# A change to a kernel

A Trainium2 kernel in Tile for eight cores. Each change is traced through the code before it is run; then its result is given, and at the end why.

## The inputs

From the reference program:

~~~python
kernel_name = 'mk_vit_tower_d1_tok_img2048_r4_2ebb69'
~~~

The reference program's inputs, by name, type and shape, before any split over the cores:

~~~text
x: bfloat16 [4, 1, 128, 128]
L0_tok_blocks: bfloat16 [512, 64]
L0_attn_w_qkv: bfloat16 [1536, 512]
L0_attn_w_proj: bfloat16 [512, 512]
L0_attn_b_proj: bfloat16 [512]
L0_ffn_up_weight: bfloat16 [2048, 512]
L0_ffn_down_weight: bfloat16 [512, 2048]
L0_ffn_up_scale: bfloat16 [2048]
L0_ffn_down_scale: bfloat16 [512]
L0_ffn_output_scale: bfloat16 [1]
~~~

## The kernel

This version passes the check below.

~~~python
import concourse.bass as bass
import concourse.tile as tile
from concourse import mybir
from concourse.libnrt import PhysicalAddress, get_dma_mask_from_physical, logical_to_physical_core_id
BF = mybir.dt.bfloat16
F32 = mybir.dt.float32
ALU = mybir.AluOpType
AF = mybir.ActivationFunctionType
AX = mybir.AxisListType
ET = mybir.EngineType
NODE = 128
def input_shard_spec():
    return {
        "x": (("core_a", "hbm"), None, None, None),
        "L0_attn_w_proj": (None, ("core_b", "hbm")),
        "L0_ffn_up_weight": (("core_b", "hbm"), None),
        "L0_ffn_down_weight": (None, ("core_b", "hbm")),
        "L0_ffn_up_scale": ("core_b",),
    }
def phys_of(arm, r):
    lg = arm.logical - arm.logical % 8 + r
    return logical_to_physical_core_id(lg, arm.node_id_4, trn_type="TRN2")
def mask_to(arm, r):
    return get_dma_mask_from_physical(arm.pa.phys, phys_of(arm, r))
def dst(arm, r, ap, sem):
    pa = PhysicalAddress.from_phys(phys_of(arm, r))
    assert pa.rid == arm.pa.rid
    return bass.Dst(ap, rid=pa.rid, pnc=pa.pnc, write_sem=sem.sem)
def send(cc, arm, r, out_ap, in_ap, sem, loc):
    pa = PhysicalAddress.from_phys(phys_of(arm, r))
    assert pa.rid == arm.pa.rid
    cc.remote_dma(out_ap, in_ap, remote_sem=sem, pid=pa.pnc, routing_id=pa.rid, dma_engine_mask=mask_to(arm, r), local_sem=loc)
def n_engines(arm, src, d):
    return bin(get_dma_mask_from_physical(phys_of(arm, src), phys_of(arm, d))).count("1")
def kernel(tc, ins, outs):
    nc = tc.nc
    with tc.sbuf_pool(name="sb", bufs=1) as sb, tc.psum_pool(name="ps", bufs=1) as ps:
        atr = sb.tile([128, 2, 2, 128], BF, name="atr")
        yrecv = sb.tile([128, 512], BF, name="yrecv")
        fin = sb.tile([128, 2, 8, 256], BF, name="fin")
        wpr = sb.tile([128, 4, 513], BF, name="wpr")
        upr = sb.tile([128, 4, 512], BF, name="upr")
        mtq = sb.tile([128, 2, 128], BF, name="mtq")
        dnr = sb.tile([128, 4, 512], BF, name="dnr")
        with tc.manual_schedule():
            with tc.collective(replica_groups=[list(range(8))],
                               shared_outs=[atr[:], yrecv[:], fin[:], wpr[:], upr[:], dnr[:], mtq[:]], sems=11) as cc:
                body(tc, nc, ins, outs, sb, ps, cc, atr, yrecv, fin, wpr, upr, dnr, mtq)
def body(tc, nc, ins, outs, sb, ps, cc, atr, yrecv, fin, wpr, upr, dnr, mtq):
    out = outs[0]
    x = ins["x"]
    blocks = ins["L0_tok_blocks"]
    w_qkv = ins["L0_attn_w_qkv"]
    w_proj = ins["L0_attn_w_proj"]
    b_proj = ins["L0_attn_b_proj"]
    up_w = ins["L0_ffn_up_weight"]
    down_w = ins["L0_ffn_down_weight"]
    up_s = ins["L0_ffn_up_scale"]
    down_s = ins["L0_ffn_down_scale"]
    out_s = ins["L0_ffn_output_scale"]
    mm, tp = nc.tensor.matmul, nc.tensor.transpose
    V, S, G = nc.vector, nc.scalar, nc.gpsimd
    s_at, s_y, s_f, s_wp, s_up, s_dn, s_loc = cc.sems[0:2], (cc.sems[2], cc.sems[9]), cc.sems[3:5], cc.sems[5], cc.sems[6], cc.sems[7], cc.sems[8]
    s_q = cc.sems[10]
    def arms():
        return tc.SwitchCoreId([ET.Pool], n=NODE)
    def trp(dt=BF):
        return ps.tile([128, 1024 if dt is BF else 512], dt, tag="tr", bufs=2, name="tr")
    sm = ps.tile([128, 512], F32, tag="sm", bufs=1, name="sm")
    def mmp():
        return ps.tile([128, 512], F32, tag="mm", bufs=5, name="mm")
    xj = sb.tile([16, 128, 8], BF, name="xj")
    b_nat = sb.tile([128, 4, 64], BF, name="b_nat")
    nc.sync.dma_start(out=b_nat[:], in_=blocks[:, :].rearrange("(c p) k -> p c k", p=128))
    S.dma_start(out=xj[:], in_=x[0, 0, :, :].rearrange("r (j b) -> j r b", b=8))
    pid = nc.sync.partition_id()
    own = nc.sync.snap((pid // 2) % 2)
    w_nat = sb.tile([128, 2, 2, 512], BF, name="w_nat")
    wq_nat = sb.tile([128, 512], BF, name="wq_nat")
    for s, o in ((1, 2), (0, 1)):
        nc.sync.dma_start(
            out=w_nat[:, s, :, :],
            in_=w_qkv[bass.ds(own * 256 + 512 * o, 256), :].rearrange("(b p) n -> p b n", p=128),
        )
    nc.sync.dma_start(out=wq_nat[:], in_=w_qkv[bass.ds(nc.sync.snap(pid % 4) * 128, 128), :])
    sc_rows = sb.tile([128, 128], BF, name="sc_rows")
    V.memset(sc_rows[:], 0.0)
    hb = nc.sync.snap(pid % 2)
    for o, k in ((4, hb), (12, nc.sync.snap(1 - hb))):
        nc.sync.dma_start(out=sc_rows[o:o + 4, :], in_=up_s[bass.ds(k * 512, 512)].rearrange("(r c) -> r c", c=128))
    wp_nat = sb.tile([128, 4, 128], BF, name="wp_nat")
    nc.sync.dma_start(out=wp_nat[:], in_=w_proj[:, :].rearrange("(b p) e -> p b e", p=128))
    up_nat = sb.tile([128, 4, 512], BF, name="up_nat")
    dn_nat = sb.tile([128, 4, 512], BF, name="dn_nat")
    for k in range(2):
        nc.sync.dma_start(out=up_nat[:, 2 * k:2 * k + 2, :], in_=up_w[k * 256:(k + 1) * 256, :].rearrange("(b p) d -> p b d", p=128))
    for k in range(1):
        nc.sync.dma_start(out=dn_nat[:, 2 * k:2 * k + 2, :], in_=down_w[k * 256:(k + 1) * 256, :].rearrange("(b p) h -> p b h", p=128))
    ds_r = sb.tile([128, 512], BF, name="ds_r")
    ds_b = sb.tile([128, 512], BF, name="ds_b")
    eps5 = sb.tile([128, 1], F32, name="eps5")
    V.memset(eps5[:], 1e-5)
    ones = sb.tile([128, 256], BF, name="ones")
    V.memset(ones[:], 1.0)
    warm = sb.tile([128, 1], F32, name="warm")
    S.activation(warm[:], eps5[:], AF.Sqrt)
    wps = mmp()
    def heat(n, w=256):
        for i in range(n):
            mm(wps[0:64, 0:w], lhsT=ones[:, 0:64], rhs=ones[:, 0:w], start=True, stop=True)
    heat(8)
    identx = sb.tile([128, 129], BF, name="identx")
    def heat2(n, w=256):
        for i in range(n):
            mm(wps[64:66, 0:w], lhsT=ones[:, 0:2], rhs=ones[:, 0:w], start=True, stop=True)
    ident = identx[:, 0:128]
    V.memset(identx[:, 128:129], 1.0 / 512.0)
    G.memset(ident, 1.0)
    G.affine_select(out=ident, in_=ident, pattern=[[-1, 128]], compare_op=ALU.is_equal, fill=0.0, base=0, channel_multiplier=1)
    ones_m = sb.tile([128, 2], BF, name="ones_m")
    V.memset(ones_m[:], 1.0 / 512.0)
    uT = sb.tile([128, 256], BF, name="uT")
    V.memset(uT[64:128, :], 0.0)
    V.memset(uT[64:67, :], 1.0)
    bcT = sb.tile([128, 512], BF, name="bcT")
    V.memset(bcT[64:128, :], 0.0)
    c64 = sb.tile([128, 1], BF, name="c64")
    V.memset(c64[:], 1.0 / 64.0)
    usq_h = sb.tile([128, 128], BF, name="usq_h")
    nmh = sb.tile([128, 2], BF, name="nmh")
    V.memset(nmh[64:128, :], 0.0)
    cs_x = sb.tile([128, 1], F32, name="cs")
    V.memset(cs_x[0:64, :], -1.0 / 32.0)
    V.memset(cs_x[64:128, :], 1.0)
    cs = cs_x[0:66, :]
    ones_mm = sb.tile([128, 128], BF, name="ones_mm")
    V.memset(ones_mm[:], 1.0 / 512.0)
    bcN = sb.tile([128, 4, 128], BF, name="bcN")
    V.memset(bcN[:, :, 66:128], 0.0)
    sgn = sb.tile([66, 2], F32, name="sgn")
    V.memset(sgn[64:66, 0:1], -1.0)
    V.memset(sgn[64:65, 0:1], 1.0)
    V.memset(sgn[64:66, 1:2], -1.0)
    V.memset(sgn[64:65, 1:2], 0.0)
    sqn = sb.tile([128, 4, 2], BF, name="sqn")
    mean_f = sb.tile([128, 1], F32, name="mean_f")
    V.memset(mean_f[:], 1.0 / 512.0)
    s1 = sb.tile([128, 2], F32, name="s1")
    v_ext = sb.tile([128, 2, 2, 132], BF, name="v_ext")
    pid_a = S.partition_id()
    own_a = S.snap((pid_a // 2) % 2)
    oth_a = S.snap(1 - own_a)
    rs_b = sb.tile([128, 128], BF, name="rs_b")
    V.memset(rs_b[:], 0.0)
    mrow = sb.tile([128, 1], BF, name="mrow")
    V.memset(mrow[:], 0.0)
    V.memset(mrow[0:4, :], 1.0 / 512.0)
    G.dma_start(out=sc_rows[0:4, :], in_=b_proj[:].rearrange("(r c) -> r c", c=128))
    os_b = sb.tile([128, 1], BF, name="os_b")
    G.dma_start(out=os_b[:], in_=out_s[:].partition_broadcast(128))
    mask = sb.tile([128, 132], BF, name="mask")
    m3 = mask[:, 0:128].rearrange("p (a b) -> p a b", a=4)
    G.memset(mask[:], 1.0)
    G.affine_select(out=m3, in_=m3, pattern=[[-32, 4], [0, 32]], compare_op=ALU.is_ge, fill=0.0, base=0, channel_multiplier=1)
    G.affine_select(out=m3, in_=m3, pattern=[[32, 4], [0, 32]], compare_op=ALU.is_ge, fill=0.0, base=31, channel_multiplier=-1)
    G.tensor_copy(mask[:, 128:132], m3[:, :, 0])
    os_f = sb.tile([128, 1], F32, name="os_f")
    rsum = sb.tile([4, 1], F32, name="rsum")
    bmean = sb.tile([128, 1], F32, name="bmean")
    bpT = sb.tile([128, 4], F32, name="bpT")
    bsq = sb.tile([128, 4, 64], F32, name="bsq")
    sqb = sb.tile([128, 4], F32, name="sqb")
    nm = sb.tile([66, 1], F32, name="nm")
    S.activation(bsq[:], b_nat[:], AF.Square, scale=0.125, accum_out=s1[:, 0:1])
    V.tensor_copy(s1[:, 1:2], s1[:, 0:1])
    V.tensor_reduce(sqb[:], bsq[:], axis=AX.X, op=ALU.add)
    p_b = [mmp(), mmp(), mmp()]
    def pb(c, w=128):
        return p_b[min(c, 2)][:, (c // 3) * 129:(c // 3) * 129 + w]
    for c in range(4):
        mm(pb(c, 129)[0:64, :], lhsT=b_nat[:, c, :], rhs=identx[:], start=True, stop=True)
    nmt = sb.tile([64, 3], F32, name="nmt")
    nmj = sb.tile([64, 4], F32, name="nmj")
    S.activation(nmj[:, 0:2], p_b[2][0:64, 128:258:129], AF.Copy, scale=1.0 / 32.0, accum_out=nmt[:, 2:3])
    for k in range(2):
        S.activation(nmt[:, k:k + 1], p_b[k][0:64, 128:129], AF.Copy, scale=1.0 / 32.0)
    heat(1, 128)
    mm(sm[64:66, 4:5], lhsT=s1[:], rhs=mean_f[:], start=True, stop=True)
    p_m = mmp()
    for c in range(4):
        mm(p_m[:, 0:64], lhsT=ones_mm[:], rhs=b_nat[:, c, :], start=(c == 0), stop=(c == 3))
    bmn = sb.tile([128, 64], F32, name="bmn")
    S.copy(bmn[:], p_m[:, 0:64])
    G.tensor_tensor(bcN[:, :, 0:64], b_nat[:], bmn[:].unsqueeze(1).to_broadcast([128, 4, 64]), op=ALU.subtract)
    heat2(1, 256)
    heat2(1, 128)
    V.tensor_copy(sqn[:, :, 0], sqb[:])
    r_a = sb.tile([66, 1], BF, name="r_a")
    V.tensor_scalar(r_a[64:66, :], sm[64:66, 4:5], sgn[64:66, 0:1], None, op0=ALU.mult)
    V.tensor_tensor(sqn[:, :, 1], sqb[:], sqn[:, :, 0], op=ALU.subtract)
    V.scalar_tensor_tensor(nm[64:66, :], sm[64:66, 4:5], sgn[64:66, 1:2], r_a[64:66, :], op0=ALU.mult, op1=ALU.subtract)
    V.tensor_scalar(nm[0:64, :], nmt[:, 0:1], nmt[:, 1:2], nmt[:, 2:3], op0=ALU.add, op1=ALU.add)
    for c in (2, 3, 0, 1):
        mm(pb(c)[64:66, :], lhsT=sqn[:, c, :], rhs=ident, start=True, stop=True)
    p_u = trp()
    for i in range(8):
        tp(p_u[:, i * 16:(i + 1) * 16], xj[:, i * 16:(i + 1) * 16, :].rearrange("p a b -> p (a b)"), ident[0:16, 0:16])
    V.tensor_scalar(bcT[0:66, 256:512].rearrange("p (c k) -> p c k", c=2), p_b[2][0:66, 0:258].rearrange("p (c k) -> p c k", c=2)[:, :, 0:128],
                    cs, nm[:], op0=ALU.mult, op1=ALU.add)
    S.activation(bcT[0:66, 0:128], p_b[0][0:66, 0:128], AF.Identity, scale=cs, bias=nm[:])
    V.tensor_scalar(bcT[0:66, 128:256], p_b[1][0:66, 0:128], cs, nm[:], op0=ALU.mult, op1=ALU.add)
    uv = uT[0:64, :].rearrange("p (t i k j) -> p t i k j", t=2, k=2, j=16)
    for t, o in ((0, own_a), (1, oth_a)):
        for k in range(2):
            S.copy(uv[:, t, :, k, :], p_u[k * 64:(k + 1) * 64, bass.ds(o * 64, 64)].rearrange("p (i j) -> p i j", j=16))
    wT = sb.tile([128, 4, 512], BF, name="wT")
    wTq = sb.tile([128, 4, 128], BF, name="wTq")
    mtq_o = sb.tile([128, 128], BF, name="mtq_o")
    def w_tp(s, p):
        for b in range(2):
            for c in range(4):
                tp(p[:, c * 256 + b * 128:c * 256 + (b + 1) * 128], w_nat[:, s, b, c * 128:(c + 1) * 128], ident)
        return p
    def w_ev(s, p):
        V.tensor_copy(wT[:, :, s * 256:(s + 1) * 256], p[:].rearrange("p (c o) -> p c o", c=4))
    xcT = sb.tile([128, 4, 256], BF, name="xcT")
    scs = sb.tile([128, 16], F32, name="scs")
    xsq = sb.tile([128, 4, 256], BF, name="xsq")
    sd1 = sb.tile([128, 2], F32, name="sd1")
    rstd1 = sb.tile([128, 2], F32, name="rstd1")
    wp_s = sb.tile([128, 1], F32, name="wp_s")
    wp_c = sb.tile([128, 513], BF, name="wp_c")
    usq = sb.tile([64, 128], F32, name="usq")
    k_sb = sb.tile([128, 2, 256], BF, name="k_sb")
    pv = w_tp(1, trp())
    w_ev(1, pv)
    for k in range(8):
        mm(sm[:, 50:51], lhsT=ones_mm[:], rhs=sqn[:, k // 2, k % 2:k % 2 + 1], start=(k == 0), stop=(k == 7))
    smn = sb.tile([128, 1], F32, name="smn")
    S.copy(smn[:], sm[:, 50:51])
    dsq = sb.tile([128, 4], F32, name="dsq")
    G.tensor_tensor(dsq[:], sqb[:], smn[:].to_broadcast([128, 4]), op=ALU.subtract)
    G.tensor_copy(bcN[:, :, 64], dsq[:])
    G.tensor_tensor(bcN[:, :, 65], dsq[:], bcN[:, :, 64], op=ALU.subtract)
    G.tensor_copy(os_f[:], os_b[:])
    px = [mmp(), mmp()]
    for c in range(4):
        mm(px[c // 2][:, (c % 2) * 256:(c % 2 + 1) * 256], lhsT=bcT[:, c * 128:(c + 1) * 128], rhs=uT[:], start=True, stop=True)
    S.copy(xcT[:, 0:2, :].rearrange("p c t -> p (c t)"), px[0][:])
    V.tensor_copy(xcT[:, 2:4, :].rearrange("p c t -> p (c t)"), px[1][:])
    pq = ps.tile([128, 1024], BF, tag="mm", bufs=5, name="mm")
    for c in range(4):
        tp(pq[:, c * 128:(c + 1) * 128], wq_nat[:, c * 128:(c + 1) * 128], ident)
    mm(sm[:, 8:24], lhsT=sc_rows[:], rhs=ident[:, 0:16], start=True, stop=True)
    S.copy(wTq[:].rearrange("p c o -> p (c o)"), pq[:, 0:512])
    S.activation(xsq[:, 0:2, :], xcT[:, 0:2, :], AF.Square)
    pk = w_tp(0, trp())
    V.tensor_copy(scs[:], sm[:, 8:24])
    w_ev(0, pk)
    def x_mm(p, t, h):
        o = t * 256
        for c in range(4):
            mm(p[:, o:o + 256], lhsT=xcT[:, c, t * 128:(t + 1) * 128], rhs=wT[:, c, h * 256:(h + 1) * 256], start=(c == 0), stop=(c == 3))
    v0, v1 = mmp(), mmp()
    x_mm(v0, 0, 1)
    for b in range(4):
        mm(sm[:, 2:3], lhsT=wp_nat[:, b, :], rhs=ones_m[:, 0:1], start=(b == 0), stop=(b == 3))
    S.activation(xsq[:, 2:4, :], xcT[:, 2:4, :], AF.Square)
    S.activation(wp_s[:], sm[:, 2:3], AF.Copy, scale=-1.0)
    S.activation(wp_c[:, 512:513], sm[:, 2:3], AF.Copy)
    p_mq = mmp()
    for c in range(4):
        mm(p_mq[:, 0:128], lhsT=bcN[:, c, :], rhs=wTq[:, c, :], start=(c == 0), stop=(c == 3))
    V.tensor_scalar(mtq_o[:], p_mq[:, 0:128], cs_x[:], None, op0=ALU.mult)
    p_wp = trp()
    for b in range(4):
        tp(p_wp[:, b * 128:(b + 1) * 128], wp_nat[:, b, :], ident)
    V.memset(dn_nat[:, 2, 0:1], 0.0)
    V.tensor_scalar(wp_c[:, 0:512], p_wp[:, 0:512], wp_s[:], None, op0=ALU.add)
    nc.sync.dma_start(out=dn_nat[:, 2:4, :], in_=down_w[256:512, :].rearrange("(b p) h -> p b h", p=128))
    nc.sync.dma_start(out=ds_r[:], in_=down_s[:].partition_broadcast(128))
    for arm in arms():
        r = arm.logical % 8
        cc.remote_dma_fused([
            bass.RemoteDMATransfer(dma_engine_mask=0xFFFF, srcs=[bass.Src(mtq_o[:])],
                                   dsts=[dst(arm, k, mtq[:, r & 1, :], s_q) for k in (r, r ^ 1)]),
        ], local_sem=s_loc)
    cc.wait_inc(s_q, 32, acquire=[mtq[:]])
    for arm in arms():
        r = arm.logical % 8
        q = r & 3
        base = r & 4
        cc.remote_dma_fused([
            bass.RemoteDMATransfer(dma_engine_mask=0xFFFF, srcs=[bass.Src(wp_c[:])],
                                   dsts=[dst(arm, base + k, wpr[:, q ^ (k & 2), :], s_wp) for k in range(4)]),
        ], local_sem=s_loc)
    cc.wait_inc(s_wp, 64, acquire=[wpr[:]])
    x_mm(v1, 1, 1)
    p_k = [mmp(), mmp()]
    def k_mm(t):
        for c in range(4):
            mm(p_k[t][:, 0:256], lhsT=xcT[:, c, t * 128:(t + 1) * 128], rhs=wT[:, c, 0:256], start=(c == 0), stop=(c == 3))
        S.activation(k_sb[:, t, :], p_k[t][:, 0:256], AF.Relu)
    for t in range(2):
        for c in range(4):
            mm(sm[:, 6 + t:7 + t], lhsT=xsq[:, c, t * 128:(t + 1) * 128], rhs=ones_m[:, 0:1], start=(c == 0), stop=(c == 3))
    var1 = sb.tile([128, 2], F32, name="var1")
    V.tensor_scalar(var1[:], sm[:, 6:8], 1e-5, None, op0=ALU.add)
    S.activation(sd1[:], var1[:], AF.Sqrt)
    r2 = sb.tile([128, 2], F32, name="r2")
    V.reciprocal(r2[:], var1[:])
    V.reciprocal(rstd1[:], sd1[:])
    sd_e = sb.tile([128, 2, 8], BF, name="sd_e")
    V.tensor_scalar(sd_e[:], sd1[:].unsqueeze(2).to_broadcast([128, 2, 8]), 1e-15, None, op0=ALU.mult)
    for g in range(2):
        G.tensor_copy(v_ext[:, :, g, 128:132], rstd1[:].unsqueeze(2).to_broadcast([128, 2, 4]))
    V.tensor_scalar(v_ext[:, 0, :, 0:128], v0[:, 0:256].rearrange("p (g e) -> p g e", g=2), r2[:, 0:1], None, op0=ALU.mult)
    S.activation(v_ext[:, 1, :, 0:128], v1[:, 256:512].rearrange("p (g e) -> p g e", g=2), AF.Copy, scale=r2[:, 1:2])
    k_mm(0)
    k_mm(1)
    G.tensor_scalar(ds_b[:], ds_r[:], os_f[:], None, op0=ALU.mult)
    qT = sb.tile([128, 2, 256], BF, name="qT")
    up_o = sb.tile([128, 4, 512], BF, name="up_o")
    dn_o = sb.tile([128, 4, 512], BF, name="dn_o")
    def up_trans(c, p):
        for j in range(4):
            tp(p[:, j * 128:(j + 1) * 128], up_nat[:, j, c * 128:(c + 1) * 128], ident)
        return c, p
    def up_ev(cp):
        S.activation(up_o[:, cp[0], :], cp[1][:, 0:512], AF.Sign)
    def mm_bf():
        return ps.tile([128, 1024], BF, tag="mm", bufs=5, name="mm")
    def dn_trans(j, p):
        for db in range(4):
            tp(p[:, db * 128:(db + 1) * 128], dn_nat[:, db, j * 128:(j + 1) * 128], ident)
        return j, p
    def dn_ev(jp):
        S.activation(dn_o[:, jp[0], :], jp[1][:, 0:512], AF.Sign)
    def dn_scale(j):
        V.tensor_tensor(dn_o[:, j, :], dn_o[:, j, :], ds_b[:], op=ALU.mult)
    def ffn_send(o, dr, sem):
        for arm in arms():
            r = arm.logical % 8
            send(cc, arm, r ^ 1, dr[:], o[:], sem, s_loc)
        cc.wait_inc(sem, 16, acquire=[dr[:]])
    vk = sb.tile([128, 2, 132], BF, name="vk")
    p_q = mmp()
    for g in range(2):
        mm(p_q[:, g * 256:(g + 1) * 256], lhsT=mtq[:, g, :], rhs=uT[:], start=True, stop=True)
    S.activation(qT[:].rearrange("p g t -> p (g t)"), p_q[:], AF.Relu)
    p_kv = mmp()
    for g in range(2):
        for t in range(2):
            mm(p_kv[:, g * 132:(g + 1) * 132], lhsT=k_sb[:, t, g * 128:(g + 1) * 128], rhs=v_ext[:, t, g, :], start=(t == 0), stop=(t == 1))
    V.tensor_tensor(vk[:], p_kv[:, 0:264].rearrange("p (g e) -> p g e", g=2), mask[:].unsqueeze(1).to_broadcast([128, 2, 132]), op=ALU.mult)
    u0 = up_trans(0, trp())
    u1 = up_trans(1, trp())
    up_ev(u0)
    at = sb.tile([128, 2, 2, 128], BF, name="at")
    for t in (1, 0):
        o = 56 + t * 8
        mm(sm[:, o:o + 8], lhsT=ident, rhs=sd_e[:, t, :], start=True, stop=False)
        for g in range(2):
            mm(sm[:, o + g * 4:o + g * 4 + 4], lhsT=qT[:, g, t * 128:(t + 1) * 128], rhs=vk[:, g, 128:132], start=False, stop=(g == 1))
    rec_f = sb.tile([128, 16], F32, name="rec_f")
    rec = sb.tile([128, 2, 2, 4, 32], BF, name="rec")
    V.reciprocal(rec_f[:], sm[:, 56:72])
    for t in (1, 0):
        V.tensor_copy(rec[:, t, :, :, :].rearrange("p g h e -> p (g h) e"), rec_f[:, t * 8:(t + 1) * 8].unsqueeze(2).to_broadcast([128, 8, 32]))
    u2 = up_trans(2, mm_bf())
    num = {}
    for t in (1, 0):
        p = mmp()
        for g in range(2):
            mm(p[:, g * 128:(g + 1) * 128], lhsT=vk[:, g, 0:128], rhs=qT[:, g, t * 128:(t + 1) * 128], start=True, stop=True)
        num[t] = p
    up_ev(u1)
    at_f = sb.tile([128, 2, 256], F32, name="at_f")
    for t in (1, 0):
        S.copy(at_f[:, t, :], num[t][:, 0:256])
    up_ev(u2)
    for t in (1, 0):
        r_ps = mmp()
        for g in range(2):
            mm(r_ps[:, g * 128:(g + 1) * 128], lhsT=rec[:, t, g, :, :].rearrange("p h e -> p (h e)"), rhs=ident, start=True, stop=True)
        V.tensor_tensor(at[:, t, :, :].rearrange("p c t -> p (c t)"), r_ps[:, 0:256], at_f[:, t, :], op=ALU.mult)
        for arm in arms():
            r = arm.logical % 8
            send(cc, arm, r ^ 2, atr[:, 1 - t, :, :], at[:, t, :, :], s_at[1 - t], s_loc)
    S.activation(usq[:], uT[0:64, 0:128], AF.Square)
    up_ev(up_trans(3, trp()))
    dn_ev(dn_trans(0, trp()))
    dn_ev(dn_trans(1, mm_bf()))
    for t in range(2):
        cc.wait_inc(s_at[t], 16, acquire=[atr[:, t, :, :]])
    V.tensor_reduce(rsum[:], sc_rows[0:4, :], axis=AX.X, op=ALU.add)
    V.tensor_scalar(rs_b[0:4, :], ones[0:4, 0:128], rsum[:], None, op0=ALU.mult)
    V.tensor_copy(usq_h[0:64, :], usq[:])
    V.tensor_tensor(usq_h[64:128, :], usq[:], usq_h[0:64, :], op=ALU.subtract)
    V.tensor_scalar(nmh[0:66, 0:1], nm[:], -1.0, None, op0=ALU.mult)
    V.scalar_tensor_tensor(nmh[0:66, 1:2], nm[:], -1.0, nmh[0:66, 0:1], op0=ALU.mult, op1=ALU.subtract)
    for j in range(2):
        dn_scale(j)
    h1cT = sb.tile([128, 4, 256], BF, name="h1cT")
    ffn_send(up_o, upr, s_up)
    hps = [mmp(), mmp(), mmp()]
    def hreg(d):
        return hps[min(d, 2)][:, (d // 3) * 256:(d // 3 + 1) * 256]
    for t in (1, 0):
        for d in range(4):
            for c in range(2):
                mm(hreg(d)[:, t * 128:(t + 1) * 128], lhsT=wpr[:, c, d * 128:(d + 1) * 128], rhs=at[:, t, c, :],
                   start=(d < 3 and c == 0 and t == 1), stop=False)
    mm(sm[:, 48:49], lhsT=rs_b[:], rhs=mrow[:], start=True, stop=True)
    dn_ev(dn_trans(2, trp()))
    dn_ev(dn_trans(3, trp()))
    V.tensor_copy(bmean[:], sm[:, 48:49])
    V.tensor_scalar(bpT[:], scs[:, 0:4], bmean[:], None, op0=ALU.subtract)
    for d in range(4):
        for c in range(2):
            mm(hreg(d), lhsT=wpr[:, 2 + c, d * 128:(d + 1) * 128], rhs=atr[:, :, c, :], start=False, stop=(c == 1 and d != 2))
    for d in range(4):
        V.scalar_tensor_tensor(h1cT[:, d, :], hreg(d), bpT[:, d:d + 1], xcT[:, d, :], op0=ALU.add, op1=ALU.add)
    for j in range(2, 4):
        dn_scale(j)
    ffn_send(dn_o, dnr, s_dn)
    st2 = sb.tile([128, 6], F32, name="st2")
    mv2 = sb.tile([128, 2], F32, name="mv2")
    sd2 = sb.tile([128, 1], F32, name="sd2")
    rstd2 = sb.tile([128, 1], F32, name="rstd2")
    h1 = sb.tile([128, 512], F32, name="h1")
    hT = sb.tile([128, 8, 256], BF, name="hT")
    def ups(k):
        o = 4 + k if k < 4 else 8 + k
        return scs[:, o:o + 1]
    def up_group(x_):
        for j in range(2):
            p = mmp()
            hj = (x_ % 2) * 2 + j
            for c in range(4):
                w = (up_o if x_ < 2 else upr)[:, c, hj * 128:(hj + 1) * 128]
                mm(p[:, 0:256], lhsT=w, rhs=h1cT[:, c, :], start=(c == 0), stop=(c == 3))
            d = hT[:, 2 * x_ + j, :]
            if j == 0:
                S.activation(d, p[:, 0:256], AF.Relu, scale=ups(2 * x_ + j))
            else:
                V.tensor_scalar(d, p[:, 0:256], ups(2 * x_ + j), 0.0, op0=ALU.mult, op1=ALU.max)
    pu = [mmp(), mmp()]
    for c in range(4):
        for h in range(4):
            mm(pu[h // 2][:, (h % 2) * 256:(h % 2 + 1) * 256], lhsT=up_o[:, c, h * 128:(h + 1) * 128], rhs=h1cT[:, c, :],
               start=(c == 0 and h % 2 == 0), stop=(c == 3 and h % 2 == 1))
    for j in range(2):
        S.activation(hT[:, j, :], pu[0][:, j * 256:(j + 1) * 256], AF.Relu, scale=ups(j))
        V.tensor_scalar(hT[:, 2 + j, :], pu[1][:, j * 256:(j + 1) * 256], ups(2 + j), 0.0, op0=ALU.mult, op1=ALU.max)
    p_h = trp()
    for c in range(4):
        tp(p_h[:, c * 128:(c + 1) * 128], h1cT[:, c, 0:128], ident)
    V.bn_stats(st2[:], p_h[:, 0:512])
    V.bn_aggr(mv2[:], st2[:])
    mt = [(usq_h[:], c64[:]), (uT[:, 0:128], nmh[:, 0:1]), (uT[:, 0:128], nmh[:, 1:2])]
    mt += [(at[:, 0, c, :] if c < 2 else atr[:, 0, c - 2, :], wpr[:, c, 512:513]) for c in range(4)]
    for i, (a, b) in enumerate(mt):
        mm(sm[:, 40:41], lhsT=a, rhs=b, start=(i == 0), stop=(i == len(mt) - 1))
    m_s = sb.tile([128, 1], F32, name="m_s")
    V.tensor_tensor(m_s[:], sm[:, 40:41], bmean[:], op=ALU.add)
    up_group(2)
    up_group(3)
    S.activation(h1[:], p_h[:, 0:512], AF.Identity, bias=m_s[:])
    S.activation(sd2[:], mv2[:, 1:2], AF.Sqrt, bias=eps5[:])
    V.reciprocal(rstd2[:], sd2[:])
    ysend = sb.tile([128, 512], BF, name="ysend")
    fsrc = sb.tile([128, 2, 256], BF, name="fsrc")
    def dw(hb):
        return (dn_o if hb < 4 else dnr)[:, hb % 4, :]
    def dn_mm(t, half, stop):
        p = mmp()
        for hb in range(8):
            mm(p[:, 0:256], lhsT=hT[:, hb, t * 128:(t + 1) * 128], rhs=dw(hb)[:, half * 256:(half + 1) * 256], start=(hb == 0), stop=(stop and hb == 7))
        return p
    for half in range(2):
        cols = slice(half * 256, (half + 1) * 256)
        p = dn_mm(1, half, True)
        S.copy(ysend[:, cols], p[:, 0:256])
        for arm in arms():
            r = arm.logical % 8
            send(cc, arm, r ^ 2, yrecv[:, cols], ysend[:, cols], s_y[half], s_loc)
        cc.wait_inc(s_y[half], 16, acquire=[yrecv[:, cols]])
    for half in range(2):
        cols = slice(half * 256, (half + 1) * 256)
        p = dn_mm(0, half, False)
        mm(p[:, 0:256], lhsT=ident, rhs=yrecv[:, cols], start=False, stop=True)
        V.scalar_tensor_tensor(fsrc[:, half, :], p[:, 0:256], rstd2[:], h1[:, cols], op0=ALU.mult, op1=ALU.add)
        for arm in arms():
            r = arm.logical % 8
            if r:
                send(cc, arm, 0, fin[:, half, (r & 4) | ((r & 1) << 1) | ((r >> 1) & 1), :], fsrc[:, half, :], s_f[half], s_loc)
            else:
                cc.wait_inc(s_f[half], sum(n_engines(arm, q, 0) for q in range(1, 8)), acquire=[fin[:, half, :, :]])
    out_v = out[:, :, :].rearrange("b (t p) d -> p (b t) d", p=128)
    for arm in tc.SwitchCoreId([ET.SP], n=NODE):
        if arm.logical % 8 == 0:
            for half in range(2):
                nc.sync.dma_start(out=out[0, 0:128, half * 256:(half + 1) * 256], in_=fsrc[:, half, :])
    for half in range(2):
        for arm in tc.SwitchCoreId([ET.SP], n=NODE):
            if arm.logical % 8 == 0:
                nc.sync.dma_start(out=out_v[:, 1:8, half * 256:(half + 1) * 256], in_=fin[:, half, 1:8, :])
    for arm in arms():
        r = arm.logical % 8
        cc.wait_inc(s_loc, 16 * 8 + (2 * n_engines(arm, r, 0) if r else 0),
                    acquire_for_writing=[mtq_o[:], wp_c[:], up_o[:], dn_o[:], at[:], ysend[:], fsrc[:]], block_collective=True)
~~~

## The check

Each version is built for the chip and then run in the instruction-level simulator with its race detector on. The run must end, and the outputs must be finite and agree with the reference within bounds. A version can fail by a data race, a semaphore race, a deadlock, NaN or inf, wrong values, a read of memory that it has not written, or a refusal by the build. The simulator fills memory that was never written with NaN and refuses most reads of bytes that still belong to an earlier tile. Tile gives a tile its slot at its first write; tiles of one tag take their slots in the order in which the code first writes them, while other ready work may be reordered; a deadlock over slots is found when the kernel is built.

## Change 1, to the kernel above

~~~diff
--- before.py
+++ after.py
@@ -166,6 +166,7 @@
     G.tensor_copy(mask[:, 128:132], m3[:, :, 0])
     os_f = sb.tile([128, 1], F32, name="os_f")
     rsum = sb.tile([4, 1], F32, name="rsum")
+    usq = sb.tile([64, 128], F32, name="usq")
     bmean = sb.tile([128, 1], F32, name="bmean")
     bpT = sb.tile([128, 4], F32, name="bpT")
     bsq = sb.tile([128, 4, 64], F32, name="bsq")
@@ -209,6 +210,8 @@
                     cs, nm[:], op0=ALU.mult, op1=ALU.add)
     S.activation(bcT[0:66, 0:128], p_b[0][0:66, 0:128], AF.Identity, scale=cs, bias=nm[:])
     V.tensor_scalar(bcT[0:66, 128:256], p_b[1][0:66, 0:128], cs, nm[:], op0=ALU.mult, op1=ALU.add)
+    V.tensor_reduce(rsum[:], sc_rows[0:4, :], axis=AX.X, op=ALU.add)
+    V.tensor_scalar(rs_b[0:4, :], ones[0:4, 0:128], rsum[:], None, op0=ALU.mult)
     uv = uT[0:64, :].rearrange("p (t i k j) -> p t i k j", t=2, k=2, j=16)
     for t, o in ((0, own_a), (1, oth_a)):
         for k in range(2):
@@ -230,19 +233,26 @@
     rstd1 = sb.tile([128, 2], F32, name="rstd1")
     wp_s = sb.tile([128, 1], F32, name="wp_s")
     wp_c = sb.tile([128, 513], BF, name="wp_c")
-    usq = sb.tile([64, 128], F32, name="usq")
     k_sb = sb.tile([128, 2, 256], BF, name="k_sb")
     pv = w_tp(1, trp())
     w_ev(1, pv)
-    for k in range(8):
-        mm(sm[:, 50:51], lhsT=ones_mm[:], rhs=sqn[:, k // 2, k % 2:k % 2 + 1], start=(k == 0), stop=(k == 7))
+    for c in range(4):
+        mm(sm[:, 50:52], lhsT=ones_mm[:], rhs=sqn[:, c, :], start=(c == 0), stop=(c == 3))
     smn = sb.tile([128, 1], F32, name="smn")
-    S.copy(smn[:], sm[:, 50:51])
+    smj = sb.tile([128, 2], F32, name="smj")
+    S.activation(smj[:], sm[:, 50:52], AF.Copy, accum_out=smn[:])
     dsq = sb.tile([128, 4], F32, name="dsq")
     G.tensor_tensor(dsq[:], sqb[:], smn[:].to_broadcast([128, 4]), op=ALU.subtract)
     G.tensor_copy(bcN[:, :, 64], dsq[:])
     G.tensor_tensor(bcN[:, :, 65], dsq[:], bcN[:, :, 64], op=ALU.subtract)
     G.tensor_copy(os_f[:], os_b[:])
+    G.tensor_tensor(usq[:], uT[0:64, 0:128], uT[0:64, 0:128], op=ALU.mult)
+    G.tensor_copy(usq_h[0:64, :], usq[:])
+    G.tensor_tensor(usq_h[64:128, :], usq[:], usq_h[0:64, :], op=ALU.subtract)
+    G.tensor_scalar(nmh[0:66, 0:1], nm[:], -1.0, None, op0=ALU.mult)
+    nmn = sb.tile([66, 1], F32, name="nmn")
+    G.tensor_tensor(nmn[:], nm[:], nmh[0:66, 0:1], op=ALU.add)
+    G.tensor_scalar(nmh[0:66, 1:2], nmn[:], -1.0, None, op0=ALU.mult)
     px = [mmp(), mmp()]
     for c in range(4):
         mm(px[c // 2][:, (c % 2) * 256:(c % 2 + 1) * 256], lhsT=bcT[:, c * 128:(c + 1) * 128], rhs=uT[:], start=True, stop=True)
@@ -251,12 +261,15 @@
     pq = ps.tile([128, 1024], BF, tag="mm", bufs=5, name="mm")
     for c in range(4):
         tp(pq[:, c * 128:(c + 1) * 128], wq_nat[:, c * 128:(c + 1) * 128], ident)
+    mm(sm[:, 48:49], lhsT=rs_b[:], rhs=mrow[:], start=True, stop=True)
     mm(sm[:, 8:24], lhsT=sc_rows[:], rhs=ident[:, 0:16], start=True, stop=True)
     S.copy(wTq[:].rearrange("p c o -> p (c o)"), pq[:, 0:512])
     S.activation(xsq[:, 0:2, :], xcT[:, 0:2, :], AF.Square)
     pk = w_tp(0, trp())
     V.tensor_copy(scs[:], sm[:, 8:24])
     w_ev(0, pk)
+    V.tensor_copy(bmean[:], sm[:, 48:49])
+    V.tensor_scalar(bpT[:], scs[:, 0:4], bmean[:], None, op0=ALU.subtract)
     def x_mm(p, t, h):
         o = t * 256
         for c in range(4):
@@ -297,13 +310,16 @@
     cc.wait_inc(s_wp, 64, acquire=[wpr[:]])
     x_mm(v1, 1, 1)
     p_k = [mmp(), mmp()]
-    def k_mm(t):
-        for c in range(4):
+    def k_mm(t, cs_=range(4)):
+        for c in cs_:
             mm(p_k[t][:, 0:256], lhsT=xcT[:, c, t * 128:(t + 1) * 128], rhs=wT[:, c, 0:256], start=(c == 0), stop=(c == 3))
-        S.activation(k_sb[:, t, :], p_k[t][:, 0:256], AF.Relu)
+        if t:
+            S.activation(k_sb[:, t, :], p_k[t][:, 0:256], AF.Relu)
+    k_mm(0, range(2))
     for t in range(2):
         for c in range(4):
             mm(sm[:, 6 + t:7 + t], lhsT=xsq[:, c, t * 128:(t + 1) * 128], rhs=ones_m[:, 0:1], start=(c == 0), stop=(c == 3))
+    k_mm(0, range(2, 4))
     var1 = sb.tile([128, 2], F32, name="var1")
     V.tensor_scalar(var1[:], sm[:, 6:8], 1e-5, None, op0=ALU.add)
     S.activation(sd1[:], var1[:], AF.Sqrt)
@@ -316,7 +332,7 @@
         G.tensor_copy(v_ext[:, :, g, 128:132], rstd1[:].unsqueeze(2).to_broadcast([128, 2, 4]))
     V.tensor_scalar(v_ext[:, 0, :, 0:128], v0[:, 0:256].rearrange("p (g e) -> p g e", g=2), r2[:, 0:1], None, op0=ALU.mult)
     S.activation(v_ext[:, 1, :, 0:128], v1[:, 256:512].rearrange("p (g e) -> p g e", g=2), AF.Copy, scale=r2[:, 1:2])
-    k_mm(0)
+    S.activation(k_sb[:, 0, :], p_k[0][:, 0:256], AF.Relu)
     k_mm(1)
     G.tensor_scalar(ds_b[:], ds_r[:], os_f[:], None, op0=ALU.mult)
     qT = sb.tile([128, 2, 256], BF, name="qT")
@@ -387,20 +403,11 @@
         for arm in arms():
             r = arm.logical % 8
             send(cc, arm, r ^ 2, atr[:, 1 - t, :, :], at[:, t, :, :], s_at[1 - t], s_loc)
-    S.activation(usq[:], uT[0:64, 0:128], AF.Square)
     up_ev(up_trans(3, trp()))
     dn_ev(dn_trans(0, trp()))
     dn_ev(dn_trans(1, mm_bf()))
     for t in range(2):
         cc.wait_inc(s_at[t], 16, acquire=[atr[:, t, :, :]])
-    V.tensor_reduce(rsum[:], sc_rows[0:4, :], axis=AX.X, op=ALU.add)
-    V.tensor_scalar(rs_b[0:4, :], ones[0:4, 0:128], rsum[:], None, op0=ALU.mult)
-    V.tensor_copy(usq_h[0:64, :], usq[:])
-    V.tensor_tensor(usq_h[64:128, :], usq[:], usq_h[0:64, :], op=ALU.subtract)
-    V.tensor_scalar(nmh[0:66, 0:1], nm[:], -1.0, None, op0=ALU.mult)
-    V.scalar_tensor_tensor(nmh[0:66, 1:2], nm[:], -1.0, nmh[0:66, 0:1], op0=ALU.mult, op1=ALU.subtract)
-    for j in range(2):
-        dn_scale(j)
     h1cT = sb.tile([128, 4, 256], BF, name="h1cT")
     ffn_send(up_o, upr, s_up)
     hps = [mmp(), mmp(), mmp()]
@@ -411,17 +418,15 @@
             for c in range(2):
                 mm(hreg(d)[:, t * 128:(t + 1) * 128], lhsT=wpr[:, c, d * 128:(d + 1) * 128], rhs=at[:, t, c, :],
                    start=(d < 3 and c == 0 and t == 1), stop=False)
-    mm(sm[:, 48:49], lhsT=rs_b[:], rhs=mrow[:], start=True, stop=True)
     dn_ev(dn_trans(2, trp()))
-    dn_ev(dn_trans(3, trp()))
-    V.tensor_copy(bmean[:], sm[:, 48:49])
-    V.tensor_scalar(bpT[:], scs[:, 0:4], bmean[:], None, op0=ALU.subtract)
     for d in range(4):
         for c in range(2):
             mm(hreg(d), lhsT=wpr[:, 2 + c, d * 128:(d + 1) * 128], rhs=atr[:, :, c, :], start=False, stop=(c == 1 and d != 2))
+    d3 = dn_trans(3, trp())
+    dn_ev(d3)
     for d in range(4):
         V.scalar_tensor_tensor(h1cT[:, d, :], hreg(d), bpT[:, d:d + 1], xcT[:, d, :], op0=ALU.add, op1=ALU.add)
-    for j in range(2, 4):
+    for j in range(4):
         dn_scale(j)
     ffn_send(dn_o, dnr, s_dn)
     st2 = sb.tile([128, 6], F32, name="st2")
~~~

### Trace

1. The diff, hunk by hunk.
- `usq` is declared earlier, same shape and type.
- `rsum` and `rs_b[0:4]` are now computed on `V` just after `bcT`.
- The `sm[:, 50:51]` chain of 8 becomes a chain of 4 into `sm[:, 50:52]`. A new `smj` [128,2] F32 and `accum_out=smn` replace `S.copy`.
- `usq`, `usq_h` and `nmh` move to `G`, with a new `nmn` [66,1].
- The `sm[:, 48:49]` matmul moves before `sm[:, 8:24]`; `bmean` and `bpT` follow `w_ev(0, pk)`.
- `k_mm` is split: t=0 runs c=0,1, then the variance matmuls, then c=2,3, with its Relu later.
- The old late blocks are removed. `dn_trans(3)` moves after the `atr` matmuls, and all four `dn_scale` calls come after `h1cT`.

2. The moved reduce. `V.tensor_reduce(rsum[:], sc_rows[0:4, :], ...)` needs rows 0 to 3. They are written by `V.memset(sc_rows[:], 0.0)` and then by `G.dma_start(out=sc_rows[0:4, :], in_=b_proj...)`, both earlier in the code. `rs_b` is zeroed by `V.memset(rs_b[:], 0.0)`, and `ones` and `mrow` are set before. Can `V` waiting on that load form a cycle? The load depends on the memset, already behind it on `V`, and on nothing later. Tracked dependencies order the DMA before the reduce.

3. The four-step chain. Old trips used `sqn[:, k // 2, k % 2]`: k=0 is (0,0), k=3 is (1,1), k=7 is (3,1). New trip c sends both columns: c=0 gives (0,0),(0,1), and c=3 gives (3,0),(3,1). Column 50 holds the sum of the high parts and column 51 that of the low parts, each over 512. The accumulator output adds the two, so `smn` is the same total up to fp32 order.

Is column 51 in use elsewhere? The columns of `sm` are 2, 4, 6-7, 8-23, 40, 48, 50 and 56-71, so 51 is free. Both columns of `sqn` are written by `V` before the `pb(c)[64:66, :]` matmuls. The form Copy with `accum_out` from PSUM already stands at `nmj`/`nmt`. `smj` is only written.

4. `has_written` bits in bank `sm`. The Trainium skill's PSUM page says that a first matmul clears the bits, not the data, of the whole bank over the written quadrants. Does a start fall inside an open chain? The 50:52 chain runs c=0..3 with no other `sm` matmul between. Next come 48:49 (one matmul) and 8:24 (one matmul), then the column 2 chain of four. None interleaves. Data in column 48 survives the start at 8:24 until `V.tensor_copy(bmean[:], sm[:, 48:49])`.

Do engines collide on that bank? `S` reads 50:52 while PE next writes 48:49, and `V` reads 8:24 and 48:49 before PE writes column 2. These are same-tensor, same-bank pairs across engines, which Tile serializes; no explicit semaphore was removed.

5. `bpT` reads `scs[:, 0:4]`, written by `V.tensor_copy(scs[:], sm[:, 8:24])` ahead of it on the same engine with a tracked dependency. Its first use is the `h1cT` line, far later. `m_s` also reads `bmean` later.

6. The Pool block. `G.tensor_tensor(usq[:], uT[0:64, 0:128], uT[0:64, 0:128], op=ALU.mult)` squares values that the `S.copy` loop wrote to `uv[:, t, :, k, :]`. Both t and both k come before it in the code, so all 128 columns of the t=0 half are present. bf16 inputs with an fp32 output give the same squares as the removed activation. All operands are SBUF, so Pool's ban on PSUM is not touched.

7. `G.tensor_tensor(usq_h[64:128, :], usq[:], usq_h[0:64, :], op=ALU.subtract)` reads partitions 0-63 and writes 64-127. Is that legal on Pool? Both inputs start at 0 and the output at 64, 64 partitions each. The skill ties core k to its own 16 partitions for ordinary compute and does not say whether an output may start elsewhere. The removed `V` line had this shape, but on another engine, and no other printed `G` compute line shifts partitions. This stays the least supported point. As for stale reads between Q7 cores, the reader of `usq_h[0:64]` starts at the writer's partition; the consumer of 64:128 is PE, through a tracked dependency.

8. `nmh`. Column 0 becomes bf16(-nm). `nmn` = nm + bf16(-nm), and column 1 = -nmn = -nm - bf16(-nm), the old formula. `nm[0:64]` and `nm[64:66]` are written by `V` before `bcT`. The `V.memset(nmh[64:128, :], 0.0)` precedes, so rows 66-127 remain zero and rows 64-65 are overwritten in order. Every byte read by the mean matmul `uT[:, 0:128], nmh` is written.

9. Does the longer Pool stream delay sends into a cycle? The Pool block needs `S` copies, `V`'s `nm` and `sqb`, and PE's column 50:52 chain, none of which waits on a remote receive. `s_loc` and its 16 * 8 count see no added or removed send.

10. `k_mm` split. First call: t=0, c=0 (start=True) and c=1 into `p_k[0]`, no Relu. The variance chains write bank `sm`: t=0 c=0..3, then t=1 c=0..3. The second call runs c=2 and c=3 (stop) into `p_k[0]`. A different bank's start cannot clear `p_k[0]`'s bits. Is another start made into that bank between? `p_k[1]` is its own tile, padded to a bank, and is written only by `k_mm(1)`.

The explicit `S.activation(k_sb[:, 0, :], ...)` follows c=3, and `k_mm(1)` runs its own Relu since t is 1. Both halves of `k_sb` are filled before `p_kv`.

11. Slots of tag "mm" in first-write order: wps, three p_b, p_m, px0, px1, pq, v0, p_mq, v1, p_k0, p_k1. With 5 buffers p_k0 is the twelfth and needs a slot released; px1's last reader, the `V.tensor_copy` into `xcT[:, 2:4]`, is long before. p_k1 needs one more; pq's, read by `S.copy(wTq...)`, can serve. No cycle appears.

12. The tail. Tag "tr" keeps its order: up 3, dn 0, dn 2, dn 3, p_h. `dn_trans(3, trp())` needs the slot of dn 0, evacuated by `dn_ev` on `S` earlier. PE meets `atr` matmuls first, which wait on `s_at`; those sends need only `at`, made before. So dn 3 is later but not circular.

`for j in range(4): dn_scale(j)` reads each `dn_o[:, j]` after its Sign and multiplies once, before `ffn_send(dn_o, dnr, s_dn)`. Earlier it was 0,1 then 2,3, also once each. `ffn_send(up_o, ...)` touches none of these bytes.

13. Weighing. Values, initialised bytes, banks, slots and semaphore totals all hold. The riskiest new access is Pool's shifted write `usq_h[64:128, :]`, in bytes that PE reads only at the `mt` chain; its input order closes at `G.tensor_copy(usq_h[0:64, :], usq[:])` just before. A build refusal of the shift is the remaining doubt, with no printed rule behind it. The forecast is a pass.

Verdict before the run: it passes the check (chance of passing: 87 in 100).

### Result

The version passed the check.

## Why change 1 passed

A near version read memory that it had not written, or went out of bounds:

~~~text
concourse.bass_interp.WorkerFailure: Worker process crashed during simulation: 2 (exit code 1), 3 (exit code 1), 4 (exit code 1), 5 (exit code 1), 6 (exit code 1)
Worker 2 raised RuntimeError: Attempt to read data for sbuf tensor usq_270 (id: 66) accessed memory that's uninitialized
(The other workers' errors are in this exception's `raised`, and on stderr.)
~~~

From that version to this one (the hunks that bear on the fault; 5 others are left out):

~~~diff
--- before.py
+++ after.py
@@ -245,4 +247,11 @@
     G.tensor_tensor(bcN[:, :, 65], dsq[:], bcN[:, :, 64], op=ALU.subtract)
     G.tensor_copy(os_f[:], os_b[:])
+    G.tensor_tensor(usq[:], uT[0:64, 0:128], uT[0:64, 0:128], op=ALU.mult)
+    G.tensor_copy(usq_h[0:64, :], usq[:])
+    G.tensor_tensor(usq_h[64:128, :], usq[:], usq_h[0:64, :], op=ALU.subtract)
+    G.tensor_scalar(nmh[0:66, 0:1], nm[:], -1.0, None, op0=ALU.mult)
+    nmn = sb.tile([66, 1], F32, name="nmn")
+    G.tensor_tensor(nmn[:], nm[:], nmh[0:66, 0:1], op=ALU.add)
+    G.tensor_scalar(nmh[0:66, 1:2], nmn[:], -1.0, None, op0=ALU.mult)
     px = [mmp(), mmp()]
     for c in range(4):
@@ -397,10 +409,4 @@
     for t in range(2):
         cc.wait_inc(s_at[t], 16, acquire=[atr[:, t, :, :]])
-    V.tensor_reduce(rsum[:], sc_rows[0:4, :], axis=AX.X, op=ALU.add)
-    V.tensor_scalar(rs_b[0:4, :], ones[0:4, 0:128], rsum[:], None, op0=ALU.mult)
-    V.tensor_copy(usq_h[0:64, :], usq[:])
-    V.tensor_tensor(usq_h[64:128, :], usq[:], usq_h[0:64, :], op=ALU.subtract)
-    V.tensor_scalar(nmh[0:66, 0:1], nm[:], -1.0, None, op0=ALU.mult)
-    V.scalar_tensor_tensor(nmh[0:66, 1:2], nm[:], -1.0, nmh[0:66, 0:1], op0=ALU.mult, op1=ALU.subtract)
     h1cT = sb.tile([128, 4, 256], BF, name="h1cT")
     ffn_send(up_o, upr, s_up)
@@ -413,9 +419,5 @@
                 mm(hreg(d)[:, t * 128:(t + 1) * 128], lhsT=wpr[:, c, d * 128:(d + 1) * 128], rhs=at[:, t, c, :],
                    start=(d < 3 and c == 0 and t == 1), stop=False)
-    mm(sm[:, 48:49], lhsT=rs_b[:], rhs=mrow[:], start=True, stop=True)
     dn_ev(dn_trans(2, trp()))
-    V.tensor_copy(bmean[:], sm[:, 48:49])
-    V.tensor_scalar(bpT[:], scs[:, 0:4], bmean[:], None, op0=ALU.subtract)
-    S.activation(usq[:], uT[0:64, 0:128], AF.Square)
     for d in range(4):
         for c in range(2):
~~~

The easiest break is `usq`. The change moves its writer and its readers, and code order decides which comes first.

In the near version the readers stood after the `s_at` waits: `V.tensor_copy(usq_h[0:64, :], usq[:])` and the subtract into `usq_h[64:128, :]`. The only writer, `S.activation(usq[:], uT[0:64, 0:128], AF.Square)`, stood further down, after `dn_ev(dn_trans(2, trp()))`. A read written before any write has no producer to depend on. The run reported that a read of `usq_270` "accessed memory that's uninitialized". The message names the tensor but no instruction; the copy is likely the reader, being first in the code.

In this version the late writer and readers are gone. `G.tensor_tensor(usq[:], uT[0:64, 0:128], uT[0:64, 0:128], op=ALU.mult)` stands directly before `G.tensor_copy(usq_h[0:64, :], usq[:])`, and the `S.copy` loop has filled `uT[0:64, 0:128]` earlier. In the original kernel the Square stood just after the `at` sends, ahead of the copy.

The rule comes from the message and the check: for most reads, the bytes read must be written, in code order, before the read.

The trace in hindsight. The forecast was right. Step 6 comes nearest to the fault: it names the new writer of `usq` and shows that both t and both k of the `S.copy` loop precede it; step 13 puts the copy just before the shifted subtract. No step says outright that this writer stands before the copy, which is the order that the near version broke. The recounts hold: p_k0 is the twelfth "mm" tile, dn 3 follows dn 0 by two "tr" tiles, and eight local sends match 16 * 8.

Step 7 left open whether Pool accepts inputs at partition 0 with an output at 64. The result settles that the build and the simulator accept it; a chip was not run. Step 7 argued from the lack of a rule on that point. No step rested on left-out lines.

To carry over. When a producer and its consumers are moved in separate edits, find in code order the first write and the first read of the buffer, and check that the write still comes first.
